# A change to a kernel

A Trainium2 kernel in Tile. Each change is traced through the code before it is run; then its result is given, and at the end why.

## The inputs

From the reference program:

~~~python
kernel_name = 'mk_conv_preact_d4_conv_nchw128_c5f77c'
~~~

The reference program's inputs, by name, type and shape:

~~~text
x: float32 [8, 128, 56, 56]
L0_conv_W_qkv: float32 [128, 384]
L0_conv_b_qkv: float32 [384]
L0_conv_lepe_w: float32 [128, 1, 3, 3]
L0_conv_lepe_b: float32 [128]
L0_conv_W_o: float32 [128, 128]
L0_conv_b_o: float32 [128]
L1_conv_gamma: float32 [128]
L1_conv_beta: float32 [128]
L1_conv_w_in: float32 [256, 128]
L1_conv_b_in: float32 [256]
L1_conv_w_ih: float32 [512, 256]
L1_conv_b_ih: float32 [512]
L1_conv_w_hh: float32 [512, 512]
L1_conv_b_hh: float32 [512]
L1_conv_w_out: float32 [128, 512]
L1_conv_b_out: float32 [128]
L2_conv_w3: float32 [128, 128, 3, 3]
L2_conv_w1: float32 [128, 128]
L2_conv_b: float32 [128, 128]
L3_conv_w1: float32 [128, 128, 3, 3]
L3_conv_w2: float32 [128, 128, 3, 3]
L3_conv_gamma1: float32 [128]
L3_conv_beta1: float32 [128]
L3_conv_mean1: float32 [128]
L3_conv_var1: float32 [128]
L3_conv_gamma2: float32 [128]
L3_conv_beta2: float32 [128]
L3_conv_mean2: float32 [128]
L3_conv_var2: float32 [128]
~~~

## The kernel

This version passes the check below. Parts that the changes do not touch are left out, as marked.

~~~python
import itertools
from contextlib import ExitStack
import ml_dtypes
import numpy as np
import concourse.bass as bass
import concourse.tile as tile
from concourse import mybir
from concourse._compat import with_exitstack
F32 = mybir.dt.float32
I32 = mybir.dt.int32
BF16 = mybir.dt.bfloat16
U32 = mybir.dt.uint32
AF = mybir.ActivationFunctionType
ALU = mybir.AluOpType
AX = mybir.AxisListType
PSUM = bass.MemoryType.PSUM
P = 128
B = 8
HW = 56
NPX = HW * HW
NW = 7
WS = 8
NWIN = NW * NW
WPX = WS * WS
BLK = NW * WPX
NBLK = NPX // BLK
TOPK = 4
# ... lines 28 to 31 left out
HP = PW // 2
SPAN = WS // 2 * HP
# ... lines 34 to 37 left out
TC = 186
LEAD = NCH * TC - NPX
WARM = 56
# ... lines 41 to 44 left out
def conv_stack_kernel(ctx: ExitStack, tc: tile.TileContext, a: dict, out: bass.AP):
    nc = tc.nc
    const = ctx.enter_context(tc.tile_pool(name="const", bufs=1))
    xpool = ctx.enter_context(tc.tile_pool(name="x", bufs=1))
    small = ctx.enter_context(tc.tile_pool(name="small", bufs=2))
    dram = ctx.enter_context(tc.tile_pool(name="dram", bufs=1, space=bass.MemoryType.DRAM))
    X = xpool.tile([P, B, NPX], F32, name="X")
# ... lines 52 to 56 left out
    def load_x(b, lo, hi, engine):
        cols = slice(lo * BLK, hi * BLK)
        engine.dma_start(X[:, b, cols], a["x"][b][:, cols])
# ... lines 60 to 64 left out
    root = const.tile([P, 1], F32, name="root")
# ... lines 66 to 68 left out
    def inv_std(var, n, name):
        sd = small.tile([P, n], F32, name=f"sd_{name}", tag=f"sd{n}")
        nc.scalar.activation(sd, var, AF.Sqrt, bias=eps)
        r = small.tile([P, n], F32, name=f"r_{name}", tag=f"r{n}")
        nc.vector.reciprocal(r, sd)
        return sd, r
    def channel_stats(b, mv, name):
        st = small.tile([P, NBLK, 6], F32, name=f"st_{name}", tag="st")
        for i in range(NBLK):
            nc.vector.bn_stats(st[:, i, :], X[:, b, i * BLK : (i + 1) * BLK])
        nc.vector.bn_aggr(mv, st.rearrange("p i s -> p (i s)"))
    def group_stats(mean, var, n, psum, tag, name):
        pm = psum.tile([P, n], F32, name=f"pm_{name}", tag=tag)
        nc.tensor.matmul(pm, gavg, mean, start=True, stop=True)
        gm = small.tile([P, n], F32, name=f"gm_{name}", tag=f"gm{n}")
        nc.vector.tensor_copy(gm, pm)
        d = small.tile([P, n], F32, name=f"d_{name}", tag=f"d{n}")
        nc.vector.tensor_sub(d, mean, gm)
        e = small.tile([P, n], F32, name=f"e_{name}", tag=f"e{n}")
# ... lines 88 to 91 left out
        return gm, d, pv
    def group_norm(b, psum, tag, name, mv=None):
        if mv is None:
            mv = small.tile([P, 2], F32, name=f"mv_{name}", tag="mv")
            channel_stats(b, mv, name)
        gm, _, pv = group_stats(mv[:, 0:1], mv[:, 1:2], 1, psum, tag, name)
        _, r = inv_std(pv, 1, name)
        return gm, r
# ... lines 100 to 105 left out
    with ExitStack() as l0:
        c0 = l0.enter_context(tc.tile_pool(name="c0", bufs=1))
        strip = l0.enter_context(tc.tile_pool(name="strip", bufs=2))
        win = l0.enter_context(tc.tile_pool(name="win", bufs=2))
        ps_s = l0.enter_context(tc.tile_pool(name="ps_s", bufs=1, space=PSUM))
        ps_t = l0.enter_context(tc.tile_pool(name="ps_t", bufs=1, space=PSUM))
# ... lines 112 to 141 left out
        vpix = [dram.tile([NWIN + 1, WPX, P], F32, name=f"vpix{i}", tag=f"vpix{i}") for i in range(B)]
# ... lines 143 to 148 left out
                    vimg[k][lo : lo + 2, :, at : at + HP].rearrange("l c x -> c l x"),
                    vrow[0][:, : 2 * HP].rearrange("p (l x) -> p l x", l=2),
                )
        OUTS = 2 * NW
        outs = c0.tile([P, OUTS, WPX], F32, name="outs")
        xw = samp.tile([P, NWIN, WPX], F32, name="xw", bufs=1)
        xwf = xw.rearrange("p w x -> p (w x)")
        qs, ks, selrs, v3s, lepes, st1, norms = {}, {}, {}, {}, {}, {}, {}
# ... lines 157 to 163 stand in the diff
            return pool.tile(shape, dtype, name=name, tag=tag)
        def store(wait, engine, dst, src):
            if wait:
                later.append(lambda: nc.gpsimd.dma_start(dst, src))
            else:
                engine.dma_start(dst, src)
        def measure(b):
            st = norms[b] = {}
            mv = small.tile([P, 2], F32, name=f"mv0_{b}", tag="mv0", bufs=3)
            stt = small.tile([P, NBLK, 6], F32, name=f"st0_{b}", tag="st0", bufs=3)
            def stats(i):
                nc.vector.bn_stats(stt[:, i, :], X[:, b, i * BLK : (i + 1) * BLK])
# ... lines 176 to 180 left out
            def mean_end():
                st["gm"] = small.tile([P, 1], F32, name=f"gm0_{b}", tag="gm0", bufs=4)
                nc.vector.tensor_copy(st["gm"], st["pm"])
                d = small.tile([P, 1], F32, name=f"d0_{b}", tag="d0")
                nc.vector.tensor_sub(d, mv[:, 0:1], st["gm"])
                st["e"] = small.tile([P, 1], F32, name=f"e0_{b}", tag="e0")
                nc.vector.tensor_mul(st["e"], d, d)
                nc.vector.tensor_add(st["e"], st["e"], mv[:, 1:2])
            def var_mm():
                st["pv"] = psum([P, 1], f"pv0_{b}")
                nc.tensor.matmul(st["pv"], gavg, st["e"], start=True, stop=True)
            def first_root():
                sd = small.tile([P, 1], F32, name="sd0", tag="sd1")
# ... lines 194 to 200 stand in the diff
                y = st["r"] = small.tile([P, 1], F32, name=f"r0_{b}", tag="r0", bufs=4)
                nc.vector.tensor_scalar(v, st["pv"], EPS, None, ALU.add)
                nc.vector.tensor_scalar(t.bitcast(I32), v.bitcast(I32), 1, None, ALU.logical_shift_right)
                nc.vector.tensor_scalar(
                    y.bitcast(I32), t.bitcast(I32), -1.0, float(0x5F3759DF), ALU.mult, ALU.add
                )
                for c in (3.0, 12.0, 768.0):
# ... lines 208 to 213 stand in the diff
            xm = samp.tile([P, NWIN], F32, name=f"xm_{b}", tag="xm", bufs=1)
            first = samp.tile([P, NWIN, WPX], F32, name="vp_first", tag="kT") if b == 0 else None
            kT = samp.tile([P, NWIN, WPX], F32, name=f"kT_{b}", tag="kT")
            ks[b] = kT
            def normalise(i, scalar=False):
                dst = xw[:, i * NW : (i + 1) * NW, :].rearrange("p j (a c u v) -> p a c u j v", a=2, c=2, u=4)
                src = X[:, b, i * BLK : (i + 1) * BLK].rearrange("p (u a j v c) -> p a c u j v", u=4, a=2, v=4, c=2)
                for k in itertools.product(range(2), range(2)):
                    to, x = dst[:, k[0], k[1]], src[:, k[0], k[1]]
                    if scalar:
                        nc.scalar.activation(to, x, AF.Identity, bias=st["off"], scale=st["r"])
                    else:
                        nc.vector.tensor_scalar(to, x, st["gm"], st["r"], ALU.subtract, ALU.mult)
            def sums(i):
                wins = slice(i * NW, (i + 1) * NW)
                nc.vector.tensor_reduce(xm[:, wins], xw[:, wins, :], AX.X, ALU.add)
# ... lines 230 to 237 left out
            def keys_end(i):
                dst = kT[:, i * NW : (i + 1) * NW, :].rearrange("p w x -> p (w x)")
                nc.scalar.activation(dst, st["pk", i], AF.Identity, bias=bqkv[:, 1:2])
            def image_mm(i):
                st["pv", i] = psum([P, 4 * WS // 2, NW, WS // 2], f"pvt_{b}_{i}")
                x = xw[:, i * NW : (i + 1) * NW, :].rearrange("p j (s v) -> p s j v", v=WS // 2)
                nc.tensor.matmul(st["pv", i], wvi, x, start=True, stop=True)
            def image_end(i):
                t = vrow[(b * NBLK + i) % 2]
                to = t.rearrange("p (s x) -> p s x", s=4)[:, :, :SPAN].rearrange("p s (u x) -> p s u x", x=HP)
                nc.scalar.activation(
                    to[:, :, :, : HP - 1], st["pv", i].rearrange("p (s u) j v -> p s u (j v)", s=4),
# ... lines 250 to 265 left out
            def pixels_end(n):
# ... lines 267 to 270 left out
                else:
                    t = vps[(b * NW + n) % 2]
# ... lines 273 to 276 left out
                if n < NW - 1:
# ... lines 278 to 280 left out
                else:
                    nc.scalar.copy(mixed(t[:WPX, :1]), straight(pv[:WPX, :1]))
                    store(b, nc.sync, vpix[b][w0], t[:WPX, 0, :])
# ... lines 284 to 287 left out
            def means_end():
                st["qk"] = []
                for s, (mul, bias) in enumerate(((QSCALE / WPX, bqs), (1.0 / WPX, bqkv[:, 1:2]))):
                    t = samp.tile([P, NWIN], F32, name=f"qkw_{b}_{s}", tag=f"qkw{s}", bufs=1)
                    nc.vector.tensor_scalar(t, st["pw"][:, s], mul, bias, ALU.mult, ALU.add)
                    st["qk"].append(t)
# ... lines 294 to 296 left out
            def route_end():
# ... lines 298 to 303 left out
                sel = samp.tile([NWIN, TOPK], I32, name=f"sel_{b}", tag="sel", bufs=1)
                nc.vector.tensor_scalar(sel, topi[:, :TOPK], float(NWIN - 1), None, ALU.min)
                selrs[b] = samp.tile([1, NWIN * TOPK], I32, name=f"selr_{b}", tag="selr")
# ... lines 307 to 317 left out
        def queries(b, i):
            st = {}
            def mm():
                st["pq"] = psum([P, BLK], f"pq_{b}_{i}")
                nc.tensor.matmul(st["pq"], wqkv[:, :P], xwf[:, i * BLK : (i + 1) * BLK], start=True, stop=True)
            def end():
                q = qs[b, i] = strip.tile([P, NW, 2, WPX], F32, name=f"q_{b}_{i}", tag="q", bufs=2)
                for h in range(2):
                    nc.scalar.activation(
                        q[:, :, h], st["pq"].rearrange("p (j x) -> p j x", x=WPX), AF.Identity,
                        bias=qbias[:, h : h + 1], scale=qscale[:, h : h + 1],
                    )
            return fill(mm, end)
        def neighbours(b, i):
            t = strip.tile([P, MID, SPAN], F32, name=f"v3_{b}_{i}", tag="v3", bufs=1)
            flat = vimg[b % 2].rearrange("l (c g) x -> (l c) g x", g=MID)
            for k in range(4):
                at = (i * WS // 2 + k // 2) * HP + k % 2
                n = min(SPAN, HP * HP - at)
                nc.gpsimd.dma_start(t[k * CL : (k + 1) * CL, :, :n], flat[:, :, at : at + n])
            v3s[b, i] = t
        def depthwise(b, i):
            st, odd = {}, (b * NBLK + i) % 2
            def mm():
                t = v3s.pop((b, i))
                pl = st["pl"] = psum([P, 4, 8, 4, 4], f"plep_{b}_{i}")
                part = list(t.ap[0])
                for m in range(4):
                    for g in range(4):
                        n = 4 * g + m
                        patch = bass.AP(t.tensor, t.offset + n * SPAN, [part, [4, NW], [HP, 4], [1, 4]])
                        nc.tensor.matmul(
                            pl[g * CL : (g + 1) * CL, m, odd : odd + NW], wlep[:, n, :], patch, start=True, stop=True,
                        )
            def end():
                nc.vector.memset(st["pl"][:, :, (1 - odd) * NW], 0.0)
                t = lepes[b * NBLK + i] = strip.tile([P, 4, 4, CL], F32, name=f"lep_{b}_{i}", tag="lep")
                nc.vector.transpose(
                    t.rearrange("p m n r -> p (m n r)"), st["pl"].rearrange("p m j u v -> p (m j u v)")
                )
                if (b, i) != (B - 1, NBLK - 1):
                    later.append(lambda: neighbours(*divmod(b * NBLK + i + 1, NBLK)))
            return fill(mm, end, True)
        def join(p):
# ... lines 362 to 368 stand in the diff
        def project(b, i):
            st, cols = {}, slice(i * BLK, (i + 1) * BLK)
            def mm():
                st["py"] = psum([P, 2, 2, 4, HW // 2], f"py_{b}_{i}")
                at = (b * NBLK + i) % 2 * NW
                x = outs[:, at : at + NW].rearrange("p j (s v) -> p s j v", v=WS // 2)
                nc.tensor.matmul(st["py"].rearrange("p a c u (j v) -> p (a c u) j v", v=WS // 2), wo, x, start=True, stop=True)
            def end():
                x = X[:, b, cols].rearrange("p (u a x c) -> p a c u x", u=4, a=2, c=2)
                for k in itertools.product(range(2), range(2)):
                    to, y = x[:, k[0], k[1]], st["py"][:, k[0], k[1]]
                    nc.vector.scalar_tensor_tensor(to, y, bo2, to, ALU.add, ALU.add)
                later.append(lambda: nc.gpsimd.dma_start(xkeep[b][:, cols], X[:, b, cols]))
            return fill(mm, end)
        def measured(b, i):
            if i == 0:
                st1[b] = small.tile([P, NBLK, 6], F32, name=f"st1_{b}", tag="st1")
            nc.vector.bn_stats(st1[b][:, i, :], X[:, b, i * BLK : (i + 1) * BLK])
            if i == NW - 1:
                nc.vector.bn_aggr(mv1[:, b, :], st1[b].rearrange("p i s -> p (i s)"))
        wins, pairs = {}, {}
# ... lines 390 to 392 left out
        def loaded(src, engine):
            return nc.values_load_multi_w_load_instructions(
                src, engines=[engine], min_val=0, max_val=NWIN - 1,
                skip_runtime_bounds_check_because="indices of maxima over 49 values, clamped to 48",
            )[1]
        def chosen(W, t, engine):
            if (engine, W, t) not in known:
                b, w = divmod(W, NWIN)
                if engine == mybir.EngineType.Activation:
                    at = selrs[b].rearrange("p (w t) -> p w t", t=TOPK)[:, w : min(w + 8, NWIN), t]
                    known.update(((engine, W + k, t), v) for k, v in enumerate(loaded(at, engine)))
                else:
                    vs = loaded(selrs[b][0:1, w * TOPK : min(w + 4, NWIN) * TOPK], engine)
                    known.update(((engine, W + k // TOPK, k % TOPK), v) for k, v in enumerate(vs))
            return known[engine, W, t]
        def gather(W):
            for W in (W, W + 1):
                b, w = divmod(W, NWIN)
                i, j = divmod(w, NW)
                kw = win.tile([P, TOPK, WPX], F32, name=f"ks_{W}", tag="ks", bufs=5)
                for t in range(TOPK):
                    at = chosen(W, t, mybir.EngineType.Pool)
                    nc.gpsimd.tensor_copy(kw[:, t : t + 1, :], ks[b][:, bass.ds(at, 1), :])
                wins[W] = dict(kw=kw.rearrange("p t x -> p (t x)"), qm=qs[b, i][:, j])
        def section(W, c):
            return 4 * (W % RING) + 2 * c + 1
        def fetch(p, last=None):
            for W, t in itertools.product((2 * p, 2 * p + 1), range(TOPK)):
                if last is not None and last != ((W % 2, t) == (1, TOPK - 1)):
                    continue
                h = (t % 2) * WPX
                engine, kind = {0: (nc.scalar, ET.Activation), 2 * TOPK - 1: (nc.gpsimd, ET.Pool)}.get(
                    W % 2 * TOPK + t, (nc.sync, ET.SP))
                dma = engine.dma_start(
                    ring[h : h + WPX, section(W, t // 2), :],
                    vpix[W // NWIN][bass.ds(chosen(W, t, kind), 1)].rearrange("o x c -> (o x) c"),
                )
                if kind == ET.Pool:
                    continue
                dma.then_inc(landed[W % RING], 16)
                tc.no_tile_sem_insts.add(dma.ins.name)
# ... lines 434 to 440 stand in the diff
                w = wins[2 * p + o]
# ... lines 442 to 453 stand in the diff
            nc.gpsimd.tensor_tensor(halves[:, :, :, 1], nmax, halves[:, :, :, 0], ALU.subtract)
        def flip(p):
            t = pairs[p]["flip"] = psum([P, 2, P], f"flip_{p}", BF16)
            for o in range(2):
                nc.tensor.transpose(t[:, o, :], halves[:, o].rearrange("p g c -> p (g c)"), ident)
        def flipped(p):
            t = pairs[p]["nm"] = win.tile([P, 2, P], BF16, name=f"nm_{p}", tag="nm", bufs=1)
            nc.scalar.copy(t, pairs[p]["flip"])
        def shifted(p):
            s_ = pairs[p]
            s_["t"] = [ps_t.tile([P, 2, 2, P], F32, name=f"t_{p}_{g}", tag=f"t{g}") for g in range(4)]
            for g in range(4):
                r = slice(g * CL, g * CL + 2)
                nc.tensor.matmul(
                    s_["t"][g], ones[r],
                    s_["nm"][r].rearrange("p (o c) q -> p o c q", c=1).broadcast_to((2, 2, 2, P)),
                    start=True, stop=False, skip_group_check=True,
                )
            for o in range(2):
                w = wins.pop(2 * p + o)
                for c in range(2):
                    for g in range(4):
                        h = slice(g * CL, (g + 1) * CL)
                        nc.tensor.matmul(
                            s_["t"][g][:, o, c], w["kw"][h, c * P : (c + 1) * P],
                            w["qm"][h].rearrange("p h x -> p (h x)"),
                            start=False, stop=(o == 1 and c == 1), skip_group_check=True,
                        )
            s_["e"] = []
        def exponentials(p, g):
            s_ = pairs[p]
            s_["e"].append(win.tile([P, 2, 2, P], F32, name=f"e_{p}_{g}", tag="e", bufs=6))
            nc.scalar.activation(s_["e"][g], s_["t"][g], AF.Exp)
        def values(p):
            s_ = pairs[p]
            flat = ring.rearrange("p s c -> p (s c)")
            for W in (2 * p, 2 * p + 1):
                nc.tensor.wait_ge(landed[W % RING], 16 * (TOPK - W % 2) * (W // RING + 1))
            po = s_["po"] = psum([P, 2, 4, 2, MID], f"po_{p}")
            for o in range(2):
                for h in range(2):
                    for c in range(2):
                        for g in range(4):
                            at = (section(2 * p + o, c) - h) * P + 2 * g + h
                            mm = nc.tensor.matmul(
                                po[g * CL : (g + 1) * CL, h, :, o], flat[:, at : at + 8 * CL - 7 : 8],
                                s_["e"][g][:, o, c, h * WPX : (h + 1) * WPX], start=(c == 0), stop=(c == 1),
# ... lines 501 to 503 left out
        def turned(p):
            s_ = pairs[p]
            t = s_["turned"] = win.tile([P, 2, 4, CL], F32, name=f"turned_{p}", tag="turned", bufs=1)
            nc.vector.transpose(t.rearrange("p h k r -> p (h k r)"), s_["po"].rearrange("p h k o x -> p (h k o x)"))
        def divide(p):
            t = pairs[p]["turned"]
            part, at = list(t.ap[0]), t.offset
            den = bass.AP(t.tensor, at + 16, [part, [CL, 4], [4 * CL - 16, 2]])
# ... lines 512 to 525 stand in the diff
            return made[make, b]
        def job(ready, due, get, scalar=False, size=ONE, name=None, behind=()):
            jobs.append((due, ready, len(jobs), get, scalar, size, name, behind))
        def hook(p, f):
            hooks.setdefault(p, []).append(f)
        def pair_of(b, w):
            return (b * NWIN + w) // 2
        order = l0.enter_context(ExitStack())
        order.enter_context(tc.manual_schedule(engines={ET.PE, ET.Activation, ET.DVE, ET.Pool}))
# ... lines 535 to 539 left out
        nc.scalar.activation(root, eps, AF.Sqrt)
        warm(3, BLK)
        warm(4, P)
        stats, mean, var = made[measure, 0] = measure(0)
# ... lines 544 to 549 left out
        nc.vector.tensor_scalar(bqs, bqkv[:, 0:1], QSCALE, None, ALU.mult)
        nc.vector.tensor_scalar(qscale, hmask, QSCALE, None, ALU.mult)
        nc.vector.tensor_scalar(qbias, hmask, bqs, None, ALU.mult)
        _, keys, image, pixels, means, route, normalise, sums = made[preparation, 0] = preparation(0)
        for i in (1, 3, 5):
            normalise(i, True)
        for f, i in ((normalise, 0), (normalise, 2), (sums, 0), (sums, 1), (normalise, 4), (sums, 2), (sums, 3),
                     (normalise, 6), (sums, 4), (sums, 5), (sums, 6), (once(measure, 1)[0], 0),
                     (once(measure, 1)[0], 1)):
# ... lines 559 to 561 left out
        run(means)
        pixels[0][0]()
        run(route)
        pixels[0][1]()
        run(queries(0, 0))
        for i in range(2, 4):
            once(measure, 1)[0](i)
        for f in (image[0], image[1], *pixels[1:]):
# ... lines 570 to 583 stand in the diff
            nc.tensor.matmul(t, wo, lbv, start=True, stop=True)
            nc.vector.tensor_add(bo2, t, bo)
        hook(0, offset)
        for b in range(B):
# ... lines 588 to 596 stand in the diff
                for i in range(NBLK):
                    hook(max(at[i] - 8, FIRST + i // 2), lambda b=b, i=i: load_x(b, i, i + 1, nc.gpsimd))
            for i in range(4 * (b == 1), NBLK):
                loose.append((at[i] - (b > 1), at[i], 5, lambda b=b, i=i: once(measure, b)[0](i)))
            job(at[-1] + 1, at[-1] + (3 if b == 1 else 5), lambda b=b: once(measure, b)[1], False, LIGHT, ("mean", b))
            job(at[-1] + 2, at[-1] + (4 if b == 1 else 6), lambda b=b: once(measure, b)[2], False, LIGHT,
                ("var", b), [("mean", b)])
            at = [pair_of(b - 1, i * NW) - 5 for i in range(NBLK)]
            if b == 1:
# ... lines 606 to 619 stand in the diff
        plan = {}
        for p in range(FIRST, END + 6):
            ready = [t for t in jobs if t[1] <= p and all(placed.get(k, p) < p for k in t[7])]
            light, long = (next((t for t in ready if t[5] == k), None) for k in (LIGHT, LONG))
            ready = [t for t in ready if t[5] == ONE]
            one = next((t for t in ready if not t[4]), None)
            if long:
                two = long
            else:
                two = next((t for t in ready if t is not one), None)
            if light and two and two[4] and p < light[0]:
                light = None
            plan[p] = (one, two, light)
            for t in filter(None, plan[p]):
                assert p <= t[0], ("late", p, t)
                jobs.remove(t)
                placed[t[6]] = p
        assert not jobs
        weight = dict.fromkeys(range(FIRST - 1, END + 6), 0)
        for b, i in itertools.product(range(B), range(NBLK)):
# ... lines 640 to 648 stand in the diff
            p = min(range(lo, min(hi, END + 5) + 1), key=lambda p: (weight[p], p))
            weight[p] += n
            hook(p, f)
        weights = []
        def fetch_gates():
            t = samp.tile([P, NWIN, WPX], F32, name="w_gates", tag="kT").rearrange("p w x -> p (w x)")
            weights.extend((t[:, : KH * RH].rearrange("p (k h) -> p k h", h=RH),
                            t[:, KH * RH : (KH + KI) * RH].rearrange("p (k h) -> p k h", h=RH)))
# ... lines 657 to 660 left out
            nc.sync.dma_start(weights[2], a["w_in_t"])
            nc.sync.dma_start(weights[3], a["w_out_t"].rearrange("(k p) o -> p k o", p=P))
        hook(pair_of(B - 1, 2 * NW), fetch_gates)
        hook(END - 8, fetch_ends)
        cut = 0
        for k, (name, n) in enumerate(VECTORS):
            hook(END // 2 + k, lambda name=name, n=n, cut=cut: nc.gpsimd.dma_start(
                vecs[:, cut : cut + n], a["L1_conv_" + name].rearrange("(c p) -> p c", p=P)))
            cut += n
# ... lines 670 to 679 stand in the diff
            later.clear()
        def every(fs):
            for f in fs:
                f()
        def rest():
            every(tails)
            tails.clear()
        def root_table(p):
            if p == END - 1:
                nc.scalar.activation(root, eps, AF.Sqrt)
# ... lines 690 to 702 stand in the diff
                    acts[f"exp{g}"] = lambda g=g: exponentials(p + 1, g)
# ... lines 704 to 711 stand in the diff
                acts["gather"] = lambda: gather(2 * p + 6)
            if one:
                acts.update(one=one[0], end1=one[1])
            if two:
                acts.update(two=two[0], end2=two[1])
            if light:
                acts.update(light=light[0], lit=light[1])
            longer = plan[p][1] and plan[p][1][5] == LONG
            for name in (LONGER if longer else SHORT).split():
                if name in acts:
                    slot = dict(one="two", two="one").get(name, name) if longer else name
                    begun.append(SLOTS.get(slot, SLOTS["tails"]))
                    acts[name]()
# ... lines 725 to 732 left out
        for _ in range(n):
            nc.tensor.matmul(t, gavg, gavg, start=True, stop=True)
    with ExitStack() as l1:
        c1 = l1.enter_context(tc.tile_pool(name="c1", bufs=1))
        pre = ExitStack()
        ps_1 = pre.enter_context(tc.tile_pool(name="ps_1", bufs=1, space=PSUM))
        whh, wih, win_t, wout = weights
        at = np.cumsum([0] + [n for _, n in VECTORS])
# ... lines 741 to 750 left out
        gm, d, pv = group_stats(mean, var, B, ps_1, "pa", "l1")
# ... lines 752 to 756 left out
        nc.vector.tensor_reduce(mu, t, AX.X, ALU.add)
        nc.vector.tensor_scalar(mu, mu, 1.0 / B, None, ALU.mult)
        ctr = keep.tile([P, B], F32, name="ctr")
        nc.vector.scalar_tensor_tensor(ctr, sd, mu, gm, ALU.mult, ALU.add)
# ... lines 761 to 767 left out
        nc.vector.tensor_reduce(vb, vr, AX.X, ALU.add)
        nc.vector.tensor_scalar(vb, vb, 1.0 / B, None, ALU.mult)
        sdb, rb = inv_std(vb, 1, "l1b")
        nc.scalar.activation(root, sdb, AF.Tanh)
        nc.vector.tensor_mul(rb, rb, gamma)
        scl = keep.tile([P, B], F32, name="scl")
        nc.vector.tensor_scalar(scl, r, rb, None, ALU.mult)
# ... lines 775 to 777 left out
        ps_r = fast.enter_context(tc.tile_pool(name="ps_r", bufs=1, space=PSUM))
        ps_a = fast.enter_context(tc.tile_pool(name="ps_a", bufs=1, space=PSUM))
        NC = NCH * B
# ... lines 781 to 786 left out
        def pieces(t):
            c = 0 if t >= LEAD else 1
            at = c * TC + t - LEAD
            return c, X[:, :, at : at + (NCH - 1 - c) * TC + 1 : TC].rearrange("p b c -> p c b")
        CHUNK = 32
        cuts = list(range(0, TC, CHUNK)) + [TC]
        own_, rest = X[:, 0, : TC - LEAD], X[:, 0, TC - LEAD :].rearrange("p (c t) -> p c t", t=TC)
        tiles = [rest[:, :, lo:hi] for lo, hi in zip(cuts, cuts[1:])]
        tiles.insert(-1, own_[:, : cuts[-2] - LEAD])
        tiles.append(own_[:, cuts[-2] - LEAD :])
# ... lines 797 to 804 left out
        def centred(s):
            xn = row.tile([P, 2, NCH, B], F32, name=f"xn_{s}", tag="xn")
            for t in range(2):
# ... lines 808 to 814 left out
                nc.gpsimd.tensor_tensor(
                    xn[:, t, c:], xn[:, t, c:],
                    scl.rearrange("p (o b) -> p o b", o=1).broadcast_to((P, NCH - c, B)), ALU.mult,
                )
            return xn
        def shrunk(s, xn):
            inp = row.tile([P, KI, 2, NC], F32, name=f"inp_{s}", tag="inp")
            pis = []
            for m in range(KI):
                pi = ps_a.tile([P, 2, NCH, B], F32, name=f"pi_{s}_{m}", tag=f"pi{m}")
                nc.tensor.matmul(pi, win_t[:, m * P : (m + 1) * P], xn, start=True, stop=True)
                pis.append(pi.rearrange("p t c b -> p t (c b)"))
# ... lines 827 to 869 left out
        def step(s, g, prev, hs):
            ps = [ps_r.tile([P, 2, NC], F32, name=f"ps_{s}_{f}", tag=f"ps{f}") for f in range(2)]
            def mm(f, ks):
                for i in range(2):
                    m = 2 * f + i
                    for k in ks:
                        nc.tensor.matmul(
                            ps[f][:, i], whh[:, k, m * P : (m + 1) * P],
# ... lines 878 to 880 left out
            def end(f, n):
                v = row.tile([P, 2, NC], F32, name=f"v_{s}_{f}", tag=f"v{f}")
                for i in range(0, 2, n):
                    to = hs[f][:, s % 2, i : i + n].rearrange("p k c b -> p k (c b)")
                    x = g[:, 2 * f + i : 2 * f + i + n]
                    if prev:
                        nc.vector.tensor_tensor(v[:, i : i + n], ps[f][:, i : i + n], x, ALU.add)
                        x = v[:, i : i + n]
                    nc.scalar.activation(to, x, AF.Tanh)
# ... lines 890 to 907 left out
        with tc.manual_schedule(engines={ET.PE, ET.Activation, ET.DVE, ET.Pool}):
            END = WARM + TC
# ... lines 910 to 917 left out
            for s in range(0, END, 2):
# ... lines 919 to 922 left out
                if more:
                    ahead = shrunk(s + 2, xn)
# ... lines 925 to 931 left out
                if more:
                    inp, d, nxt = ahead, differences(s + 2, ahead), gates(s + 2)
# ... lines 934 to 973 left out
        while part.shape[1] > held.shape[1]:
            half = part.shape[1] // 2
            out_ = part[:, :half] if half > held.shape[1] else held
            nc.gpsimd.tensor_tensor(out_, part[:, :half], part[:, half:], ALU.mult)
            part = out_
        nc.scalar.activation(root, prev[1][:, 1, 1, 0, 0:1], AF.Sqrt, bias=eps, scale=0.0)
        fast.close()
    between.close()
    def convolutions(held=None):
        with ExitStack() as l2:
            c2 = l2.enter_context(tc.tile_pool(name="c2", bufs=1))
            few = l2.enter_context(tc.tile_pool(name="few", bufs=2))
# ... lines 986 to 1019 left out
            class Norm:
# ... lines 1021 to 1025 left out
                def stats(self, i):
                    if not self.known:
                        nc.vector.bn_stats(self.st[:, i, :], X[:, self.b, i * BLK : (i + 1) * BLK])
# ... lines 1029 to 1033 left out
                def mean_end(self):
                    self.gm = few.tile([P, 1], F32, name=f"gm_{self.name}", tag="gm2")
                    nc.vector.tensor_copy(self.gm, self.pm)
                    self.e = few.tile([P, 1], F32, name=f"e_{self.name}", tag="e2")
                    nc.vector.tensor_sub(self.e, self.mv[:, 0:1], self.gm)
# ... lines 1039 to 1043 left out
                def root(self):
# ... lines 1045 to 1049 left out
                def normal(self, cs):
# ... lines 1051 to 1053 left out
                    nc.vector.tensor_scalar(
                        pads[self.b % 2][:, lo:hi, 1 : 1 + HW],
                        X[:, self.b, (lo - 1) * HW : (hi - 1) * HW].rearrange("p (u v) -> p u v", v=HW),
                        self.gm, self.r, ALU.subtract, ALU.mult,
# ... lines 1058 to 1085 left out
            def add(n):
                b, i = divmod(n, NBLK)
                cols = slice(i * BLK, (i + 1) * BLK)
                nc.vector.scalar_tensor_tensor(
                    X[:, b, cols], pcs.pop(n).rearrange("p u v -> p (u v)"), bsum, X[:, b, cols], ALU.add, ALU.add
                )
            def transformed(name):
# ... lines 1093 to 1098 left out
                def first():
                    dve.tensor_scalar(at[:, 0], g[:, 0], 0.25, None, ALU.mult)
                    dve.tensor_copy(at[:, 5], g[:, 2])
                return u, [
# ... lines 1103 to 1106 left out
                    lambda: dve.scalar_tensor_tensor(at[:, 4], g[:, 2], 4.0, g[:, 0], ALU.mult, ALU.add),
                    lambda: dve.scalar_tensor_tensor(at[:, 3], g[:, 1], 2.0, at[:, 4], ALU.mult, ALU.add),
                    lambda: dve.scalar_tensor_tensor(at[:, 4], g[:, 1], -2.0, at[:, 4], ALU.mult, ALU.add),
                    lambda: (dve.tensor_scalar(at[:, 1:3], at[:, 1:3], -1.0 / 6, None, ALU.mult),
                             dve.tensor_scalar(at[:, 3:5], at[:, 3:5], 1.0 / 24, None, ALU.mult)),
# ... lines 1112 to 1121 left out
            def judge():
                ones = few.tile([P, 1], F32, name="ones")
                worst = few.tile([P, 1], F32, name="worst")
                def gather():
                    nc.vector.memset(ones, 1.0)
                    nc.vector.tensor_reduce(worst, held, AX.X, ALU.min)
# ... lines 1128 to 1131 left out
                return gather, count
            mv3 = few.tile([P, B, 2], F32, name="mv3", bufs=1)
            st3 = few.tile([P, NBLK, 6], F32, name="st3", bufs=1)
            def stats3(b, i):
                nc.vector.bn_stats(st3[:, i, :], X[:, b, i * BLK : (i + 1) * BLK])
# ... lines 1137 to 1142 left out
            def scales(gm, sd, lo, hi):
                r, off = rs[:, lo:hi], offs[:, lo:hi]
                nc.vector.reciprocal(r, sd)
                nc.vector.tensor_tensor(off, gm, r, ALU.mult)
                nc.vector.tensor_scalar(off, off, -1.0, None, ALU.mult)
                nc.vector.tensor_scalar(shs[:, lo:hi], off, bn[1][1], None, ALU.add)
# ... lines 1149 to 1153 left out
            def six(dst, src, func, bias, scale):
                rows = lambda t: t.rearrange("p k (r t) -> p k r t", t=H4)
                nc.scalar.activation(dst[:, 1:5], src, func, bias=bias, scale=scale)
                to, of = rows(dst), rows(src)
                nc.scalar.activation(to[:, 0, :, 1:], of[:, 3, :, : H4 - 1], func, bias=bias, scale=scale)
                nc.scalar.activation(to[:, 5, :, : H4 - 1], of[:, 0, :, 1:], func, bias=bias, scale=scale)
            def part3(k):
                return parts3[k % 2][:, :, : (CUT[k + 1] - CUT[k]) * H4]
            def normal3(b, k):
                cols = slice((CUT[k] - 1) * HW, (CUT[k + 1] - 1) * HW)
                six(part3(k), X[:, b, cols].rearrange("p (x k) -> p k x", k=4), AF.Identity,
# ... lines 1165 to 1168 left out
            with ExitStack() as order:
# ... lines 1170 to 1179 left out
                norms[0].root()
# ... lines 1181 to 1184 left out
                nc.vector.tensor_reduce(bsum, bmat, AX.X, ALU.add)
                for i in range(1, NBLK):
                    norms[1].stats(i)
                for n in range(B * NBLK):
                    b, i = divmod(n, NBLK)
                    if i == 0 and b + 2 <= B:
                        norms.append(Norm((b + 2) % B, f"l2_{b + 2}"))
# ... lines 1192 to 1196 left out
                    if i == 2:
                        then.var_mm()
                        then.root()
# ... lines 1200 to 1212 left out
                    if b + 1 == B and i == 3:
                        scales(then.gm, then.sd, 0, 1)
                    if b + 1 == B and i in (4, 5):
                        normal3(0, i - 4)
                    if b + 1 < B:
                        for c in {3: (0, 1), 4: (2,), 6: (3, 4)}.get(i, ()):
# ... lines 1219 to 1228 left out
                    if i == 0 and b in (1, 3):
                        weights.append(transformed(f"w{(b + 1) // 2}c_t"))
# ... lines 1231 to 1241 left out
            for i in range(2):
# ... lines 1243 to 1245 left out
                edges.append(e)
            def column_sums(v, lo, img, name, last=nc.vector, quick=False):
# ... lines 1248 to 1256 left out
                def inner():
                    nc.vector.tensor_tensor(fg, img[:, 0:4:3], img[:, 2:6:3], ALU.subtract)
                    nc.vector.scalar_tensor_tensor(ab, img[:, 1:3], -4.0, img[:, 3:5], ALU.mult, ALU.add)
                    last.tensor_tensor(at[1], ab[:, 1], ab[:, 0], ALU.add)
                    last.tensor_tensor(at[2], ab[:, 1], ab[:, 0], ALU.subtract)
                def ends():
                    for k, m in ((3, 2.0), (4, -2.0)):
                        nc.vector.scalar_tensor_tensor(at[k], ce[:, 0], m, ce[:, 1], ALU.mult, ALU.add)
                    nc.vector.scalar_tensor_tensor(at[0], fg[:, 0], 4.0, ce[:, 1], ALU.mult, ALU.add)
                    nc.vector.scalar_tensor_tensor(at[5], ce[:, 0], -4.0, fg[:, 1], ALU.mult, ALU.subtract)
                return outer, inner, ends
            def products(u, v, i, name):
                pc = []
                for pair in ((1, 3), (2, 4), (0, 5)):
                    bank = ps_w.tile([P, 2, 256], F32, name=f"{name}_{pair[0]}", tag="pw")[:, :, : RB * H4]
                    pc.append(bank)
# ... lines 1273 to 1283 left out
            def outputs(m, c, name, between):
# ... lines 1285 to 1291 left out
                nc.vector.scalar_tensor_tensor(w[:, 1], d[:, 1], 8.0, d[:, 0], ALU.mult, ALU.add)
                nc.vector.scalar_tensor_tensor(at[:, 2], s[:, 1], 4.0, s[:, 0], ALU.mult, ALU.add)
                nc.vector.scalar_tensor_tensor(at[:, 1], d[:, 1], 2.0, d[:, 0], ALU.mult, ALU.add)
# ... lines 1295 to 1297 left out
            class Rest:
# ... lines 1299 to 1301 left out
                def mean_end(self):
                    self.gm, self.e = (few.tile([P, B - 1], F32, name=f"{k}_rest", bufs=1) for k in "ge")
                    nc.vector.tensor_copy(self.gm, self.pm)
                    nc.vector.tensor_sub(self.e, mv3[:, 1:, 0], self.gm)
# ... lines 1306 to 1310 left out
                def root(self):
                    sd = few.tile([P, B - 1], F32, name="sd_rest", bufs=1)
                    nc.scalar.activation(sd, self.pv, AF.Sqrt, bias=eps)
                    scales(self.gm, sd, 1, B)
# ... lines 1315 to 1321 left out
            def block(u, v, i, name, small=lambda: None, first=None):
                m = products(u, v, i, name)
                small()
# ... lines 1325 to 1333 left out
            def layer3(b, begin):
                more, rest = b + 1 < B, Rest()
                for i in range(NB):
                    name = f"pc3a_{b}_{i}"
                    small = {2: rest.mean_mm, 3: rest.var_mm}.get(i) if b == 0 else None
                    y = block(ua, va, i, name, small or (lambda: None), begin.get(i))
                    def relu(i=i, y=y, name=name):
# ... lines 1341 to 1345 left out
                        waiting.append(ends)
# ... lines 1347 to 1354 left out
                for i in range(NB):
                    name = f"pc3b_{b}_{i}"
                    y = block(ub, vb, i, name)
                    def affine(i=i, y=y, name=name):
# ... lines 1359 to 1373 left out
                        for h in range(n):
                            part(h)
                            waiting.append(lambda h=h: residual(h))
# ... lines 1377 to 1416 left out
def sequential_rnn(tc, a, X, c1, win_t, wih, whh, wout, bine, bg, bout, ctr, scl):
    nc = tc.nc
    with ExitStack() as st:
        seq = st.enter_context(tc.tile_pool(name="seq", bufs=1))
        row = st.enter_context(tc.tile_pool(name="seqrow", bufs=2))
        ps_r = st.enter_context(tc.tile_pool(name="sps_r", bufs=1, space=PSUM))
# ... lines 1423 to 1425 left out
def _sequential_rnn(tc, a, X, c1, row, ps_r, ps_h, ps_a, win_t, wih, whh, wout, bine, bg, bout, ctr, scl):
# ... lines 1427 to 1487 left out
    def recur(i, between):
        u = next(uid)
        todo = list(between)
        every = HW / max(1, len(todo))
# ... lines 1492 to 1525 left out
def _layouts(inputs):
    g = {k: np.asarray(v) for k, v in inputs.items()}
    ch = np.arange(P)
    one = np.float32
# ... lines 1530 to 1537 left out
        (ty, py), (tx, px) = divmod(y + dy, 2), divmod(x + dx, 2)
# ... lines 1539 to 1586 left out
~~~

## The check

Each version is built for the chip and then run in the instruction-level simulator with its race detector on. The run must end, and the outputs must be finite and agree with the reference within bounds. A version can fail by a data race, a semaphore race, a deadlock, NaN or inf, wrong values, a read of memory that it has not written, or a refusal by the build. The simulator fills memory that was never written with NaN and refuses most reads of bytes that still belong to an earlier tile. Tile gives a tile its slot at its first write; tiles of one tag take their slots in the order in which the code first writes them, while other ready work may be reordered; a deadlock over slots is found when the kernel is built.

## Change 1, to the kernel above

~~~diff
--- before.py
+++ after.py
@@ -157,7 +157,7 @@
         later, tails = [], []
         def fill(pe, end=None, scalar=False):
             return pe, end or (lambda: None), scalar
-        banks = itertools.cycle([(ps, f"{k}{g}") for k, ps in (("s", ps_s), ("t", ps_t)) for g in range(4)])
+        banks = itertools.cycle([(ps_s, "s0"), (ps_s, "s1")] + [(ps_t, f"t{g}") for g in range(4)])
         begun = []
         def psum(shape, name, dtype=F32):
             pool, tag = begun[-1] if begun else next(banks)
@@ -194,7 +194,7 @@
                 nc.scalar.activation(sd, st["pv"], AF.Sqrt, bias=eps)
                 st["r"] = small.tile([P, 1], F32, name="r0_0", tag="r0", bufs=4)
                 nc.vector.reciprocal(st["r"], sd)
-                st["off"] = small.tile([P, 1], F32, name="off", tag="off", bufs=1)
+                st["off"] = small.tile([P, 1], F32, name="off0", tag="off")
                 nc.vector.tensor_scalar(st["off"], st["gm"], st["r"], -1.0, ALU.mult, ALU.mult)
             def var_end():
                 v, t = (small.tile([P, 1], F32, name=f"nr{k}_{b}", tag=f"nr{k}") for k in range(2))
@@ -208,6 +208,8 @@
                     nc.vector.scalar_tensor_tensor(t, y, v, y, ALU.mult, ALU.mult)
                     nc.vector.scalar_tensor_tensor(y, t, -c, y, ALU.add, ALU.mult)
                 nc.vector.tensor_scalar(y, y, -1.0 / 8192, None, ALU.mult)
+                st["off"] = small.tile([P, 1], F32, name=f"off_{b}", tag="off")
+                nc.vector.tensor_scalar(st["off"], st["gm"], y, -1.0, ALU.mult, ALU.mult)
             return stats, fill(mean_mm, mean_end), fill(var_mm, var_end if b else first_root)
         def preparation(b):
             st = norms.pop(b)
@@ -362,7 +364,7 @@
             to = pairs[p]["ot"].rearrange("p k h (q c) -> p k (h q) c", c=FEW)
             for s in sorted({2 * p // NW, (2 * p + 1) // NW}):
                 x = lepes[s][:, :, p - s * NW // 2].rearrange("p m (k c) -> p k m c", c=FEW)
-                nc.gpsimd.tensor_tensor(to, to, x, ALU.add)
+                nc.vector.tensor_tensor(to, to, x, ALU.add)
         def back(p):
             to = outs[:, 2 * p % OUTS : 2 * p % OUTS + 2].rearrange("p o (k x) -> p k o x", k=4)
             nc.vector.transpose(to, pairs.pop(p)["ot"].rearrange("p k h c -> p k (h c)"))
@@ -434,7 +436,7 @@
                 tc.add_to_no_dep_group(f"rows{W}", dma.ins)
         def scores(p):
             s_ = pairs[p] = dict(
-                s=[ps_s.tile([P, 2, TOPK * WPX], F32, name=f"s_{p}_{g}", tag=f"s{g}") for g in range(4)],
+                s=[ps_s.tile([P, 2, 2, TOPK * WPX], F32, name=f"s_{p}_{k}", tag=f"s{k}") for k in range(2)],
                 nmax=win.tile([P, 2, 4], F32, name=f"nmax_{p}", tag="nmax"),
             )
             for o in range(2):
@@ -442,12 +444,13 @@
                 for g in range(4):
                     h = slice(g * CL, (g + 1) * CL)
                     nc.tensor.matmul(
-                        s_["s"][g][:, o, :], w["qm"][h].rearrange("p h x -> p (h x)"), w["kw"][h],
+                        s_["s"][g // 2][:, g % 2, o], w["qm"][h].rearrange("p h x -> p (h x)"), w["kw"][h],
                         start=True, stop=True,
                     )
-        def maxima(p, g):
+        def maxima(p, k):
             s_ = pairs[p]
-            nc.vector.tensor_reduce(s_["nmax"][:, :, g], s_["s"][g], AX.X, ALU.max, negate=True)
+            to = s_["nmax"][:, :, 2 * k : 2 * k + 2].rearrange("p o g -> p g o")
+            nc.vector.tensor_reduce(to, s_["s"][k], AX.X, ALU.max, negate=True)
         def halve(p):
             nmax = pairs[p]["nmax"]
             nc.gpsimd.tensor_copy(halves[:, :, :, 0], nmax)
@@ -512,14 +515,14 @@
             rden = win.tile([P, 4, 2, 1], F32, name=f"rden_{p}", tag="rden", bufs=1)
             nc.vector.reciprocal(rden.rearrange("p k h c -> p k (h c)"), den)
             v = bass.AP(t.tensor, at, [part, [CL, 4], [4 * CL + 16, 2], [1, 16]])
-            ot = pairs[p]["ot"] = win.tile([P, 4, 2, 16], F32, name=f"ot_{p}", tag="ot", bufs=2)
+            ot = pairs[p]["ot"] = win.tile([P, 4, 2, 16], F32, name=f"ot_{p}", tag="ot", bufs=1)
             nc.vector.tensor_tensor(ot, v, rden.broadcast_to((P, 4, 2, 16)), ALU.mult)
         def run(f):
             for part in f[:2]:
                 part()
         END, FIRST = B * NWIN // 2, -3
         LIGHT, ONE, LONG = range(3)
-        made, jobs, hooks, fixed, loose = {}, [], {}, [], []
+        made, jobs, hooks, early, loose = {}, [], {}, {}, []
         def once(make, b):
             if (make, b) not in made:
                 made[make, b] = make(b)
@@ -570,14 +573,14 @@
             run(f)
         nc.scalar.activation(root, eps, AF.Exp)
         SLOTS = dict(values=(ps_s, "s0"), flip=(ps_t, "t2"), one=(ps_t, "t0"), two=(ps_t, "t1"),
-                     light=(ps_s, "s2"), tails=(ps_s, "s1"))
+                     light=(ps_s, "s1"), tails=(ps_s, "s1"))
         def second():
             run(queries(0, 1))
             run(image[2])
         hook(-1, lambda: tails.append(second))
         for i in range(3, NBLK):
             job(-1, min(pair_of(0, (i - 2) * NW) + 1, 2 * i), lambda i=i: image[i], True)
-        hook(-1, lambda: neighbours(0, 0))
+        hook(-2, lambda: neighbours(0, 0))
         def offset():
             nc.vector.tensor_add(lbv, lb, bqkv[:, 2:3])
             t = psum([P, 1], "pbo")
@@ -588,9 +591,9 @@
             for i in range(NBLK):
                 q, last = pair_of(b, i * NW), pair_of(b, i * NW + NW - 1)
                 if b or i > 1:
-                    job(max(pair_of(b, i * NW - NW - 1) - 1, -1), q - 3, lambda b=b, i=i: queries(b, i))
-                job(q + 1, q + 1, lambda b=b, i=i: depthwise(b, i), True, LONG)
-                job(last + 3, last + 5, lambda b=b, i=i: project(b, i), name=("project", b, i))
+                    job(max(q - 5, -1), q - 5 + (i < 4 and not b), lambda b=b, i=i: queries(b, i))
+                job(q, q, lambda b=b, i=i: depthwise(b, i), True, LONG)
+                job(last + 1, last + 4, lambda b=b, i=i: project(b, i), name=("project", b, i))
         for b in range(1, B):
             at = [FIRST + 1] * NBLK if b == 1 else [pair_of(b - 2, 0) + 2 * i - 1 for i in range(NBLK)]
             if b > 1:
@@ -606,14 +609,14 @@
                 at = [max(t, 4 + 3 * i // 2) for i, t in enumerate(at)]
             due = pair_of(b, 0) - 4
             for i in range(NBLK):
-                fixed.append((at[i], 7, lambda b=b, i=i: once(preparation, b)[6](i)))
-                loose.append((at[i], min(at[i] + 2, at[-1]), 6, lambda b=b, i=i: once(preparation, b)[7](i)))
+                early.setdefault(at[i] + 1, []).append(lambda b=b, i=i: once(preparation, b)[6](i, True))
+                loose.append((at[i] + 1, min(at[i] + 3, at[-1] + 1), 6, lambda b=b, i=i: once(preparation, b)[7](i)))
                 job(at[i] + 1, due, lambda b=b, i=i: once(preparation, b)[1][i])
                 job(at[i] + 1, due if i < 2 else pair_of(b, i * NW) - 10,
                     lambda b=b, i=i: once(preparation, b)[2][i], True)
                 job(at[min(i + 1, NBLK - 1)] + 1, due - 1, lambda b=b, i=i: once(preparation, b)[3][i])
-            job(at[-1] + 1, due - 2, lambda b=b: once(preparation, b)[4], False, LIGHT, ("means", b))
-            job(at[-1] + 2, due - 1, lambda b=b: once(preparation, b)[5], False, LIGHT, ("route", b),
+            job(at[-1] + 2, due - 2, lambda b=b: once(preparation, b)[4], False, LIGHT, ("means", b))
+            job(at[-1] + 3, due - 1, lambda b=b: once(preparation, b)[5], False, LIGHT, ("route", b),
                 [("means", b)])
         jobs.sort(key=lambda t: t[:3])
         placed = {}
@@ -640,9 +643,6 @@
             p = placed["project", b, i]
             weight[p] += 7
             loose.append((p + 1, p + 1 + (b < B - 1), 5, lambda b=b, i=i: measured(b, i)))
-        for p, n, f in fixed:
-            weight[p] += n
-            hook(p, f)
         for b, (name, n) in itertools.product(range(1, B), (("mean", 9), ("var", 13), ("means", 5), ("route", 10))):
             weight[placed[name, b]] += n
         for lo, hi, n, f in sorted(loose, key=lambda t: t[0]):
@@ -670,10 +670,10 @@
         at = 2 + KI
         ih, hh = vecs[:, at : at + KH], vecs[:, at + KH : at + 2 * KH]
         hook(END // 2 + 10, lambda: nc.vector.tensor_add(bg, ih, hh))
-        SHORT = """fetch0 scores shifted gather join max0 max1 values exp0 max2 exp1 max3 halve ahead one light two flip exp2
-            root back turned divide end1 exp3 flipped lit hooks tails end2 fetch1"""
-        LONGER = """fetch0 scores shifted gather join max0 max1 values exp0 max2 exp1 max3 halve ahead two exp2 root back
-            turned divide end2 flip light one exp3 flipped lit hooks tails end1 fetch1"""
+        SHORT = """fetch0 early scores shifted gather max0 values exp0 max1 exp1 halve ahead one light two flip exp2
+            root turned divide join back end1 exp3 flipped lit hooks tails end2 fetch1"""
+        LONGER = """fetch0 early scores shifted gather max0 values exp0 max1 exp1 halve ahead two exp2 root
+            turned divide end2 join back flip light one exp3 flipped lit hooks tails end1 fetch1"""
         def ahead(p):
             for f in later:
                 f()
@@ -690,13 +690,13 @@
         for p in range(FIRST, END + 6):
             one, two, light = (t and t[3]() for t in plan[p])
             acts = {
-                "ahead": lambda: ahead(p), "hooks": lambda: every(hooks.get(p, ())), "tails": rest,
+                "ahead": lambda: ahead(p), "hooks": lambda: every(hooks.get(p, ())), "tails": rest, "early": lambda: every(early.get(p, ())),
             }
             if 0 <= p + 2 < END:
                 acts.update(scores=lambda: scores(p + 2), halve=lambda: halve(p + 2), flip=lambda: flip(p + 2),
                             flipped=lambda: flipped(p + 2))
-                for g in range(4):
-                    acts[f"max{g}"] = lambda g=g: maxima(p + 2, g)
+                for k in range(2):
+                    acts[f"max{k}"] = lambda k=k: maxima(p + 2, k)
             if 0 <= p + 1 < END:
                 acts["shifted"] = lambda: shifted(p + 1)
                 for g in range(4):
@@ -704,8 +704,8 @@
             if 0 <= p < END:
                 acts.update(values=lambda: values(p), root=lambda: root_table(p), turned=lambda: turned(p),
                             divide=lambda: divide(p))
-            if 0 <= p - 2 < END:
-                acts.update(join=lambda: join(p - 2), back=lambda: back(p - 2))
+            if 0 <= p < END:
+                acts.update(join=lambda: join(p), back=lambda: back(p))
             if p >= 0 and p + 2 < END:
                 acts.update(fetch0=lambda: fetch(p + 2, False), fetch1=lambda: fetch(p + 2, True))
             if p + 3 < END:
~~~

### Trace

1. Hunks in order.
 - `banks` cycles over six slots: s0, s1, t0..t3.
 - Tag `off`: pool default of 2 bufs, now also written in `var_end` for b>0.
 - `join` moves from Pool to DVE.
 - `scores`/`maxima`: two PSUM tiles `[P,2,2,256]` replace four `[P,2,256]`.
 - `ot`: bufs 2 to 1.
 - `fixed` becomes `early`; `light` moves from s2 to s1; `neighbours(0,0)` is hooked at -2.
 - Ready/due: `queries` q-5, `depthwise` q, `project` last+1..last+4.
 - Normalise runs on ACT at at+1; `sums`, `means`, `route` run one step later.
 - `SHORT`/`LONGER` reordered; `join`/`back` act on p instead of p-2.

2. PSUM. A score tile is 2*2*256*4 = 4096 B, two banks. Two of them plus four one-bank t tags make 8 banks, exactly the 16 KiB per partition. `s_["s"][g // 2][:, g % 2, o]` is 256 fp32, wholly inside bank g%2, so the Trainium skill's rule of one matmul output per bank holds. Each product has `start=True, stop=True`; the second `o` clears bits only, and nothing accumulates. The slots fit.

3. `maxima`: input `[P, g, o, 256]`, output `nmax[:, :, 2k:2k+2]` rearranged to `p g o`, so `[P,2,2]` and g = 2k+(g%2). k=0 fills columns 0,1 and k=1 columns 2,3, all before `halve`. A DVE read of several banks is allowed on trn2. Correct.

4. Slot order. s0: `scores` writes, `max0` frees, `values` writes, `turned` frees, next `scores`. s1: `scores`, `max1`, `light`, `lit`, then hooks (`pbo`) and `tails`, next `scores`. Does `light` on s1 collide with `tails`? Both orders give `light … lit hooks tails`, so the free comes first. A PSUM tile taken inside a hidden `route_end` line would also use s1, but no such use is printed. t2 in SHORT has `flip` before `exp2`, but `exp2` on ACT needs only `shifted`, so PE waits without a cycle. Before the loop, the printed pending tile across `run(route)` is one of six slots; lines 559 to 561 are left out.

5. `join` on DVE: all operands are SBUF fp32 with three free dims, legal for `tensor_tensor`. Are the `lepes` there in time? Depthwise (b,i) has ready = due = q = floor(7s/2), the first pair with a window of s. Pairs 0, 3, 7, 10: at p=3 windows 6 and 7 need s=0 and s=1; s=1 is written in that step's `end2`, and LONGER has `end2 join back`. Tag `lep` has two slots; s=2 at step 7 takes the slot of s=0, last read at step 3. `ot` is written by `divide` and read by `back` in the same step, so one slot suffices. `pairs.pop(p)` then follows every use of p.

6. Neighbours earlier. Depthwise(0,i) now runs at q, so `neighbours(0,i+1)` runs in `ahead` of q+1. `neighbours(0,2)` runs at step 4 before `one`/`two`, while image[3] has due 4. Is it placed by 3? In the plan, step -1 has only scalar images ready among the `ONE` jobs, so `two` = image[3]; step 0 is LONG; step 1 takes image[4], step 2 image[5], step 4 image[6]. All precede their readers (4, 8, 11, 15). `neighbours(0,0)` at -2 needs images 0 and 1, both run before the loop. For b=2, images 0,1 are due 45, but step 45 is LONG and a scalar job cannot be `one`; so they end by 44 and `neighbours(2,0)` comes at 46. That closes.

7. `xw` has one buffer. `early` for (b+1,i) runs at q(b,i)-4; `queries(b,i)` reads the block at q-5. The due slack `(i < 4 and not b)` allows q-4, but for b=1 `at` is 4,5,7,8,10,12,16, so writes fall at 5,6,8,9,11,13,17, whereas queries 2 to 6 fall at 2,5,9,12,16. Images 3 to 6 finish by step 4. For later b, image i is due q-10 and pixels T-5, before the write. Closed.

8. Tag `q`, 2 bufs: query s ends at q-5; the tile of s-2 is last read by `shifted` for pair last(s-2) = q-4, at step q-5, earlier in the order. `gather` needs qs at q-3. Both hold.

9. `outs` ring of 14 windows. `project` s reads its seven slots; `back(q+7)` can overwrite the first of them, and last+4 = q+7, a LONG step where `back` precedes `one`. Can a project land at last+4? Trace of b=1 preparation:
 - step 4 project 0; 7 project 1; 11 project 2; 14 project 3 (`one` beside LONG).
 - 15 keys 4,5; 16 query 6 and image 2; 17 LONG and pixels 5.
 - 18 pixels 6 and keys 6; 19 query(1,0) and project 4; 21 LONG and project 5.
 Project 4 was ready at 18, due 21: placed at 19. Toward T=49: step 41 pixels 5,6; 42 keys 6 beside LONG; 43 project 11, due 45. Toward T=73: 67 pixels 6 and keys 6; 68 query and project (due 70). The pattern alternates with these two parities; in 3.5 steps six ONE slots meet five jobs, so no project reaches last+4. The loose due is not exercised.

10. `assert p <= t[0]`. Queries due at their only step get `one`: 9, 12, 16, 19, 44, 68 hold above. LIGHT: b=1 mean is deferred by scalar `two` at -1 and 0, placed at 1 (its due); var at 2 (its due). Means for b=1 has 18 as both ready and due, with `two` = keys 6, nonscalar; route at 19. Means for b=3 at 67. None is late.

11. `off`: `var_end` writes it on DVE from `gm` and `y`, both ready; -gm*r as bias and r as scale give (x-gm)*r. The tile for b reuses that of b-2, whose last normalise is at pair_of(b-3,42)-4, before the var of b. `norms.pop(b)` returns the same dict. `gm0` and `r0` keep four slots.

12. `sums` i lies in at+1..min(at+3, at[-1]+1) in `hooks`, after `early` in the same step; means at at[-1]+2 follows. Keys ready at at+1 follow `early`. `xm` with one buffer is rewritten only after means of the previous image.

13. `fetch`/`landed`: increments, waits and ring indices are untouched, and `values` stays behind the same waits. The last project of the last image is ready at 196, within END+5.

14. The riskiest access is the project read of `outs` against `back` two steps earlier than before; the placements in step 9 close it. Next is `xw` overwritten by ACT, closed by query at q-5 against `early` at q-4. No certain fault was found; the remaining doubt lies in hidden lines and the tight plan. The forecast is a pass.

Verdict before the run: it passes the check (chance of passing: 80 in 100).

### Result

The version passed the check. It also gave the right result on a Trainium2 chip.

## Why change 1 passed

A near version read memory that it had not written, or went out of bounds:

~~~text
RuntimeError: Attempt to read data for sbuf tensor xm_2_4071 (id: 341) accessed memory that's potentially conflicting with
  - xm_1_1479 (line 216, id: 146)
~~~

From that version to this one:

~~~diff
--- before.py
+++ after.py
@@ -616,6 +616,6 @@
                     lambda b=b, i=i: once(preparation, b)[2][i], True)
                 job(at[min(i + 1, NBLK - 1)] + 1, due - 1, lambda b=b, i=i: once(preparation, b)[3][i])
-            job(at[-1] + 1, due - 2, lambda b=b: once(preparation, b)[4], False, LIGHT, ("means", b))
-            job(at[-1] + 2, due - 1, lambda b=b: once(preparation, b)[5], False, LIGHT, ("route", b),
+            job(at[-1] + 2, due - 2, lambda b=b: once(preparation, b)[4], False, LIGHT, ("means", b))
+            job(at[-1] + 3, due - 1, lambda b=b: once(preparation, b)[5], False, LIGHT, ("route", b),
                 [("means", b)])
         jobs.sort(key=lambda t: t[:3])
~~~

The easiest break was `means` reading `xm` before the last `sums` had filled it. `normalise` now runs through `early.setdefault(at[i] + 1, [])`, so `sums` moves to `at[i] + 1` up to `min(at[i] + 3, at[-1] + 1)`. Block 6 therefore has only step at[-1]+1, where it sits in `hooks`. Both order strings put `light` before `hooks`.

The near version allowed `means` at at[-1]+1. For b=1 (at[-1]=16), step 17 is LONG: `two` is a scalar depthwise, 17 is before the due step 18, and the plan drops `light`. Image 1 escapes. For b=2, at[-1] = pair_of(1, 42)-5 = 40. Step 41 has no LONG, and the pixel jobs that take it are not scalar, so `means` runs at 41 as `light`, ahead of the only hook of `sums` block 6. `xm` has `bufs=1`, so those seven columns still held image 1's sums. That fits the message: `xm_2_4071` read over `xm_1_1479`. The reading matmul is left out, so naming it is likely only.

`job(at[-1] + 2, due - 2, ...)` puts image 2's `means` at 43 (it is ready at 42, but 42 is a LONG step before the due step 43), after every sum; `route` becomes ready at at[-1]+3. The rule comes from the code's plan and from the checker refusing another tile's bytes. The near version on a chip: not run.

The trace in hindsight. The forecast was right. Step 12 decided it: "means at at[-1]+2 follows" is the ordering that the near version lacks, although step 14 ranked `outs` and `xw` above it.

Step 7 is false in "For later b, image i is due q-10": images 0 and 1 are due at pair_of(b,0)-4, the very step in which `early` overwrites block 0. Image 0's actual placement protects it, not that due step; step 6 had the right 45 for b=2.

Step 9's placements recount correctly, but "so no project reaches last+4" rests on an average slot count beyond the stretches walked. The pass settles that the checked plan is sound.

Steps 4 and 12 leaned on left-out lines: those before the loop and the matmul of `means`.

Step 4 is also false in "`exp2` on ACT needs only `shifted`": tag `e` has `bufs=6` and four tiles per pair, so `exp2` for pair p+1 takes the slot of pair p's first `e` tile, which `values(p)` frees. `values` precedes `flip` in both orders, so the conclusion that there is no cycle still holds.

To carry over. When a producer is moved one step later in a hand-made schedule, compare its latest step, and its place within that step, with the earliest ready step of each consumer, for every image: here image 1 escaped only because its step was LONG.
